# A change to a kernel

A Trainium2 kernel in Tile. Each change is traced through the code before it is run; then its result is given, and at the end why.

## The inputs

From the reference program:

~~~python
kernel_name = 'mk_adj_resnorm_d2_adj_64_15752b'
def setup_inputs(seed: int = 0):
    np.random.seed(seed)
    _w = jnp.asarray
    def _rec_inputs():
        import jax
        import jax.numpy as jnp
        _gk = jax.random.key(seed)
        x = -0.0005207 + 1.001 * jax.random.normal(jax.random.fold_in(_gk, 1), (16, 1024, 64), jnp.float32)
        _w = (1.0 + jnp.arange(1024, dtype=jnp.float32)) ** -0.5
        _w = _w / _w.mean()
        _pij = jnp.clip(0.015625 * _w[:, None] * _w[None, :], 0.0, 1.0)
        _a = jax.random.uniform(jax.random.fold_in(_gk, 2), (1024, 1024)) < _pij
        _a = jnp.logical_or(_a, jnp.swapaxes(_a, -1, -2))
        _a = jnp.logical_or(_a, jnp.eye(1024, dtype=bool))
        _af = _a.astype(jnp.float32)
        _af = _af * jax.random.uniform(jax.random.fold_in(_gk, 3), (1024, 1024), jnp.float32, 0.05, 1)
        adj = _af
        return x, adj
    x, adj = _rec_inputs()
    def _L0_gnn_setup():
        import jax, jax.numpy as jnp
        import numpy as np
        B, N, C_IN, C_OUT = (16, 2048, 64, 64)
        key = jax.random.key(seed)
        ks = jax.random.split(key, 7)
        scale = 1.0 / np.sqrt(C_IN)
        return {'x': jax.random.normal(ks[0], (B, N, C_IN), dtype=jnp.float32), 'adj': jax.random.uniform(ks[1], (N, N), dtype=jnp.float32), 'Wq': jax.random.normal(ks[2], (C_OUT, C_IN), dtype=jnp.float32) * scale, 'bq': jax.random.normal(ks[3], (C_OUT,), dtype=jnp.float32) * scale, 'Wk': jax.random.normal(ks[4], (C_OUT, C_IN), dtype=jnp.float32) * scale, 'bk': jax.random.normal(ks[5], (C_OUT,), dtype=jnp.float32) * scale, 'Wv': jax.random.normal(ks[6], (C_OUT, C_IN), dtype=jnp.float32) * scale}
    _L0_gnn_all = _L0_gnn_setup()
    _L0_gnn_in = {k: v for k, v in _L0_gnn_all.items() if k in ('Wq', 'bq', 'Wk', 'bk', 'Wv', )}
    del _L0_gnn_all
    def _L1_gnn_setup():
        import jax, jax.numpy as jnp
        import numpy as np
        B, N, IN_SIZE, K, OUT = (32, 2048, 64, 2, 64)
        NUM_MATRICES = 2 * K + 1
        key = jax.random.key(seed)
        k1, k2, k3, k4 = jax.random.split(key, 4)
        inputs_and_state = jax.random.normal(k1, (B, N, IN_SIZE), dtype=jnp.float32)
        support0 = jax.random.uniform(k2, (N, N), dtype=jnp.float32) / N
        support1 = jax.random.uniform(k3, (N, N), dtype=jnp.float32) / N
        fan_in, fan_out = (IN_SIZE * NUM_MATRICES, OUT)
        std = 1.414 * np.sqrt(2.0 / (fan_in + fan_out))
        weight = jax.random.normal(k4, (fan_in, fan_out), dtype=jnp.float32) * std
        bias = jnp.zeros((OUT,), dtype=jnp.float32)
        return {'inputs_and_state': inputs_and_state, 'support0': support0, 'support1': support1, 'weight': weight, 'bias': bias}
    _L1_gnn_all = _L1_gnn_setup()
    _L1_gnn_in = {k: v for k, v in _L1_gnn_all.items() if k in ('weight', 'bias', )}
    del _L1_gnn_all
    return {
        "x": x,
        "adj": adj,
        "L0_gnn_Wq": _L0_gnn_in["Wq"],
        "L0_gnn_bq": _L0_gnn_in["bq"],
        "L0_gnn_Wk": _L0_gnn_in["Wk"],
        "L0_gnn_bk": _L0_gnn_in["bk"],
        "L0_gnn_Wv": _L0_gnn_in["Wv"],
        "L1_gnn_weight": _L1_gnn_in["weight"],
        "L1_gnn_bias": _L1_gnn_in["bias"],
    }
~~~

## The kernel

This version passes the check below. Parts that the changes do not touch are left out, as marked.

~~~python
from contextlib import ExitStack
import concourse.bass as bass
import concourse.tile as tile
from concourse import mybir
from concourse.bass import ts
from concourse.masks import make_identity
from concourse._compat import with_exitstack
FP = mybir.dt.float32
AF = mybir.ActivationFunctionType
ALU = mybir.AluOpType
AX = mybir.AxisListType
@with_exitstack
def gnn_kernel(
    ctx: ExitStack,
    tc: tile.TileContext,
    x: bass.AP,
    adjT: bass.AP,
    wqT: bass.AP,
    bq: bass.AP,
    wkT: bass.AP,
    bk: bass.AP,
    wvT: bass.AP,
# ... lines 23 to 25 left out
):
    nc = tc.nc
    N, B, C = out.shape
    P = 128
    K8 = N // P
    NP = B // 2
    HP = NP // 2
    H = 512
    G = 16
    EPS = 1e-5
    WARM = 7
    assert 2 * C == P and N == 2 * H and B * C == 2 * H and 2 * K8 == G and B == G
    const = ctx.enter_context(tc.tile_pool(name="const", bufs=1))
    big = ctx.enter_context(tc.tile_pool(name="big", bufs=1))
    small = ctx.enter_context(tc.tile_pool(name="small", bufs=4))
    att = ctx.enter_context(tc.tile_pool(name="att", bufs=2))
    psum = ExitStack()
    pf, pacc, psc = (
        to.enter_context(tc.tile_pool(name=name, bufs=bufs, space=bass.MemoryType.PSUM))
        for to, name, bufs in ((ctx, "pf", 2), (ctx, "pacc", 1), (psum, "psc", 2))
    )
    dram = ctx.enter_context(tc.tile_pool(name="dram", bufs=2, space=bass.MemoryType.DRAM))
    ctx.enter_context(tc.manual_schedule())
    half = [slice(j * C, (j + 1) * C) for j in range(2)]
    def f_tile(name):
        return pf.tile([P, H], FP, tag="f", name=name)
    def sc_tile(name):
        return psc.tile([P, N], FP, tag="sc", name=name)
    xs = big.tile([P, NP, K8, P], FP, tag="xs", name="xs")
    aT = big.tile([P, K8, N], FP, tag="aT", name="aT")
    g2 = const.tile([P, P], FP, tag="g2", name="g2")
    nc.vector.memset(g2, 0.0)
    early = att.tile([P, N], FP, tag="oT", name="early", bufs=1)
    wqk = early[0:C, 0:128].rearrange("p (s c) -> p s c", s=2)
    w1s = early[:, 256:576].rearrange("p (s c) -> p s c", s=5)
    wv2 = const.tile([P, P], FP, tag="wv2", name="wv2")
    nc.vector.memset(wv2, 0.0)
    bks = const.tile([C, 1], FP, tag="bks", name="bks")
    b1r = const.tile([1, C], FP, tag="b1r", name="b1r")
    a_in = adjT.rearrange("(k p) i -> p k i", p=P)
    x_in = x.rearrange("p q k b c -> p q k (b c)")
    def load_x(pairs, ks):
        nc.sync.dma_start(xs[:, pairs, ks], x_in[:, pairs, ks])
    def load_a(ks, r):
        nc.sync.dma_start(aT[:, ks, ts(r, H)], a_in[:, ks, ts(r, H)])
    first = slice(0, 2)
# ... lines 72 to 91 left out
    for _ in range(WARM):
        nc.tensor.matmul(idle[:, 0:P], g2, g2, start=True, stop=True)
    ident = const.tile([P, P], FP, tag="ident", name="ident")
    make_identity(nc, ident)
    expo = const.tile([P, G], FP, tag="expo", name="expo")
    nc.vector.memset(expo, -0.5)
    ones = const.tile([1, P], FP, tag="ones", name="ones")
    nc.vector.memset(ones, 1.0)
    def centred(w):
        rows, n, _ = w.shape
        s = small.tile([P, n], FP, tag="cs", name="cs")
        nc.vector.tensor_reduce(s[0:rows], w, AX.X, ALU.add)
        nc.vector.scalar_tensor_tensor(
            w, s[0:rows, :, None].to_broadcast([rows, n, C]), -1.0 / C, w, op0=ALU.mult, op1=ALU.add
        )
    w3 = const.tile([P, 3, C], FP, tag="w3", name="w3")
    w24 = const.tile([P, C], FP, tag="w24", name="w24")
    def value_weights():
        for j in range(2):
            centred(wv2[half[j], None, half[j]])
    def mix_weights():
        nc.vector.tensor_add(w24, w1s[:, 2], w1s[:, 4])
        nc.vector.tensor_scalar(w3[:, 0], w24, 2.0, None, op0=ALU.mult)
        nc.vector.tensor_add(w3[:, 1], w1s[:, 1], w1s[:, 3])
        nc.vector.tensor_sub(w3[:, 2], w1s[:, 0], w24)
        for j in range(2):
            nc.vector.tensor_add(w3[half[j], 2], w3[half[j], 2], ident[half[j], half[j]])
        centred(w3)
    UY = big.tile([P, K8, 2 * H], FP, tag="uy", name="UY")
    XB = big.tile([P, K8, 2 * H], FP, tag="xb", name="XB")
    K4 = K8 // 2
    Q = H // 2
    S = big.tile([P, 3, K4, H], FP, tag="s", name="S")
    def a_block(r, c):
        return aT[:, K4 * c : K4 * (c + 1), H * r : H * (r + 1)]
    SIDE = {
        1: a_block(0, 0), 2: a_block(0, 1), 3: S[:, 2], 4: a_block(1, 1),
        5: S[:, 0], 6: S[:, 1], 7: a_block(1, 0),
    }
    def sums_of_adj(*which):
        for n in which:
            out, x, y, op = {
                3: (SIDE[7], SIDE[1], SIDE[7], ALU.subtract),
                2: (SIDE[6], SIDE[4], SIDE[7], ALU.subtract),
                1: (SIDE[5], SIDE[6], SIDE[1], ALU.add),
                4: (SIDE[3], SIDE[2], SIDE[6], ALU.subtract),
            }[n]
            nc.vector.tensor_tensor(out, x, y, op)
    def quarter(big_tile, h, r, c):
        t = big_tile[:, K4 * r : K4 * (r + 1), h * H + c * Q : h * H + (c + 1) * Q]
        return t.rearrange("p k (q f) -> p q k f", q=2)
    def x_quarter(h, r, c):
        q = HP * h + 2 * c
        return xs[:, q : q + 2, K4 * r : K4 * (r + 1)]
    def into(big_tile, h):
        def d(r, c, group):
            i = K4 * r + group[0]
            t = big_tile[:, i : i + len(group), h * H + c * Q : h * H + (c + 1) * Q]
            return t.rearrange("p g (q f) -> p g q f", q=2)
        return d
    def into_x(h):
        def d(r, c, group):
            q, i = HP * h + 2 * c, K4 * r + group[0]
            return xs[:, q : q + 2, i : i + len(group)].rearrange("p q g f -> p g q f")
        return d
    def place(t):
        return t.rearrange("p (k q f) -> p q k f", k=K4, q=2)
    FIRST = {
        1: "u=", 2: "00=", 4: "10=", 6: "10+p u+p", 7: "10+p 11=", 5: "11+p u+p", 3: "01=",
    }
    SECOND = {
        1: "u=", 2: "00=", 6: "u+p", 7: "10= 11=", 4: "10+p", 5: "11+p u+p", 3: "01=",
    }
    THIRD = {
# ... lines 166 to 168 left out
    class Hop:
        def __init__(self, b, d, t, u, todo):
            self.b, self.d, self.u, self.todo = b, d, u, todo
            self.side = {1: b(0, 0), 2: b(1, 0), 3: b(1, 1), 4: t[3], 5: t[0], 6: t[1], 7: t[2]}
        def sums(self, *which):
            b, s = self.b, self.side
            for n in which:
                out, x, y = {
                    1: (s[5], b(0, 1), b(0, 0)), 2: (s[6], b(1, 1), s[5]),
                    3: (s[7], s[6], b(0, 0)), 4: (s[4], b(1, 0), s[6]),
                }[n]
                nc.vector.tensor_tensor(out, x, y, ALU.subtract)
        def unit(self, po, n, i, k, split, start):
            for t in range(2 if split else 1):
                w = C if split else P
                j = i * P + t * w
                nc.tensor.matmul(
                    po[t * w : (t + 1) * w], SIDE[n][:, k, j : j + w], self.side[n][:, :, k, :],
                    start=start, stop=True, skip_group_check=True,
                )
        def product(self, po, n, group, split, first=True):
            for g, i in enumerate(group):
                for k in range(K4):
                    self.unit(po[:, ts(g, Q)], n, i, k, split, first and g % 2 == 0 and k == 0)
        def evict(self, po, n, group, copy=nc.vector.tensor_copy):
            po = po[:, 0 : len(group) * Q].rearrange("p (g q f) -> p g q f", q=2, f=P)
            u = self.u[:, group[0] : group[-1] + 1].rearrange("p g (q f) -> p g q f", q=2)
            for op in self.todo[n].split():
                if op == "u=":
                    copy(u, po)
                elif op == "u+p":
                    nc.vector.tensor_tensor(u, po, u, ALU.add)
                else:
                    d = self.d(int(op[0]), int(op[1]), group)
                    x, y = {"=": (po, u), "+p": (po, d), "+u": (u, d)}[op[2:]]
                    nc.vector.tensor_tensor(d, x, y, ALU.add)
    A4 = P // 32
    XT, GT, ACC, PU, OT, SQ, RSTD, X0T, XM = ({} for _ in range(9))
    def by_block(t):
        return t.rearrange("c (k a n) -> c a k n", k=K8, a=A4)
    def by_place(t):
        return t.rearrange("c (a k n) -> c a k n", k=K8, a=A4)
    def rows(p):
        return xs[:, p].rearrange("p k (b c) -> p (k b) c", b=2)
    def xT(p):
        if p not in XT:
            XT[p] = att.tile([P, N], FP, tag="xT", name="xT")
        return XT[p]
    def first_xT(b):
        pt = f_tile("pt")
        for k in range(4):
            nc.tensor.transpose(pt[:, ts(k, P)], xs[:, 0, 4 * b + k], ident)
        return lambda: nc.scalar.activation(
            by_place(xT(0))[:, :, 4 * b : 4 * b + 4],
            pt.rearrange("c (k a n) -> c a k n", k=4, a=A4), AF.Copy,
        )
    def transposed(p, dst):
        t = att.tile([P, N], FP, tag="t", name="blocks", bufs=1)
        nc.vector.transpose(
            t.rearrange("p (b k n) -> p k b n", b=A4, k=K8),
            xs[:, p].rearrange("p k (b n) -> p k b n", b=A4),
        )
        d = dram.tile([P, N], FP, tag="d", name="d")
        nc.sync.dma_start(d, t)
        for b in range(A4):
            nc.sync.dma_start(
                dst[32 * b : 32 * b + 32].rearrange("c (a w) -> c a w", a=A4),
                d.rearrange("(a c) (b w) -> b c a w", a=A4, b=A4)[b],
            )
    def project(p):
        GT[p] = att.tile([P, N], FP, tag="GT", name="GT")
        pq = [f_tile(f"pq{j}") for j in range(2)]
        for b in range(2):
            for j in range(2):
                nc.tensor.matmul(
                    pq[j][half[b]], g2[half[j], half[j]], xT(p)[half[j], ts(b, H)],
                    start=True, stop=True,
                )
        def evict():
            for j in range(2):
                for b in range(2):
                    g = by_block(GT[p])[half[j], 2 * b : 2 * b + 2]
                    q = pq[j][half[b]].rearrange("c (a k n) -> c a k n", a=2, k=K8)
                    if j == 0:
                        nc.vector.tensor_scalar(g, q, gb[half[b]], None, op0=ALU.add)
                    else:
                        nc.scalar.activation(g, q, AF.Identity, bias=gb[half[b]])
        return evict
    def means(p):
        XM[p] = small.tile([P, G], FP, tag="xm", name="xm", bufs=NP)
        nc.vector.tensor_reduce(XM[p], rows(p), AX.X, ALU.add)
        nc.vector.tensor_scalar(XM[p], XM[p], 1.0 / C, None, op0=ALU.mult)
    def centre(p):
        nc.vector.tensor_tensor(
            rows(p), rows(p), XM[p][:, :, None].to_broadcast([P, G, C]), ALU.subtract
        )
    def scores(p, m):
        sc = [sc_tile(f"sc{j}") for j in range(2)]
        for h in range(2):
            for j in range(2):
                nc.tensor.matmul(
                    sc[j][:, ts(h, H)], GT[p][half[j], ts(m, P)], xT(p)[half[j], ts(h, H)],
                    start=True, stop=True,
                )
        return sc
    def exps(p, m, sc):
        sm = small.tile([P, 2], FP, tag="es", name="es")
        es = []
        for j in range(2):
            nm = small.tile([P, 1], FP, tag="nm", name="nm")
            nc.vector.tensor_reduce(nm, sc[j], AX.X, ALU.max, negate=True)
            e = att.tile([P, N], FP, tag="e", name="e", bufs=4)
            nc.scalar.activation(e, sc[j], AF.Exp, bias=nm, accum_out=sm[:, j : j + 1])
            es.append(e)
        PU[p, m] = (es, sm)
    def scaled(p, m):
        es, sm = PU[p, m]
        ri = small.tile([P, 2], FP, tag="ri", name="ri")
        nc.vector.reciprocal(ri, sm)
        us = small.tile([P, 2, C], FP, tag="us", name="us")
        nc.vector.tensor_tensor(
            us, UY[:, m, ts(p, P)].rearrange("p (j c) -> p j c", j=2),
            ri[:, :, None].to_broadcast([P, 2, C]), ALU.mult,
        )
        PU[p, m] = (es, us)
    def weighted(p, m):
        if m == 0:
            ACC[p] = pacc.tile([P, N], FP, tag="acc", name="acc")
        es, us = PU.pop((p, m))
        for h in range(2):
            for j in range(2):
                nc.tensor.matmul(
                    ACC[p][half[j], ts(h, H)], us[:, j], es[j][:, ts(h, H)],
                    start=(m == 0), stop=(m == K8 - 1),
                )
    def attended(p):
        OT[p] = att.tile([P, N], FP, tag="oT", name="oT", bufs=1)
        nc.scalar.activation(by_block(OT[p]), by_place(ACC.pop(p)), AF.Copy)
    def values(p, po=None):
        po = po or [f_tile(f"po{j}") for j in range(2)]
        for k in range(K8):
            for t in range(2):
                for j in range(2):
                    n = k * P + t * C
                    nc.tensor.matmul(
                        po[j][half[t], ts(k, C)], OT[p][half[j], n : n + C], wv2[half[j], half[j]],
                        start=True, stop=True,
                    )
        def add(j):
            r = xs[:, p, :, half[j]]
            nc.vector.tensor_add(r, po[j].rearrange("p (k c) -> p k c", c=C), r)
        return [lambda j=j: add(j) for j in range(2)]
    def inv_std(sq, n):
        var = small.tile([P, n], FP, tag="var", name="var")
        rows_ = var.rearrange("p (s r) -> p s r", s=sq.shape[1]) if len(sq.shape) == 4 else var
        nc.vector.tensor_reduce(rows_, sq, AX.X, ALU.add)
        nc.vector.tensor_scalar(var, var, EPS, None, op0=ALU.add)
        rstd = small.tile([P, n], FP, tag="rstd", name="rstd", bufs=8)
        nc.gpsimd.tensor_tensor(rstd, var, expo[:, 0:n], ALU.pow)
        return rstd
    def squared(p):
        SQ[p] = att.tile([P, G, C], FP, tag="t", name="sq", bufs=1)
        nc.scalar.activation(SQ[p], rows(p), AF.Square, scale=C**-0.5)
    def spread(p):
        RSTD[p] = inv_std(SQ.pop(p), G)
    def normed(p):
        rstd = RSTD.pop(p)[:, :, None].to_broadcast([P, G, C])
        nc.vector.tensor_tensor(rows(p), rows(p), rstd, ALU.mult)
    def x0T(p):
        X0T[p] = att.tile([P, N], FP, tag="oT", name="x0T", bufs=1)
        transposed(p, X0T[p])
    def x0T_in_order(p):
        t = att.tile([P, N], FP, tag="o", name="x0T_k", bufs=1)
        nc.scalar.activation(by_block(t), by_place(X0T[p]), AF.Copy)
        X0T[p] = t
    def mix(p, kk, pm=None):
        pm = pm or [f_tile(f"pm{j}") for j in range(2)]
        pm = [t.rearrange("p (s k c) -> p s k c", s=4, k=2) for t in pm]
        for k in range(2):
            for j in range(2):
                nc.tensor.matmul(
                    pm[j][:, 0:3, k], X0T[p][half[j], ts(kk + k, P)], w3[half[j]],
                    start=True, stop=True,
                )
        def part(dst, j):
            return dst[:, kk : kk + 2, p * P + j * C : p * P + (j + 1) * C]
        def by_scalar():
            for j in range(2):
                nc.scalar.activation(part(UY, j), pm[j][:, 0], AF.Copy)
                nc.scalar.activation(part(XB, j), pm[j][:, 1], AF.Copy)
        def by_vector():
            for j in range(2):
                nc.vector.tensor_tensor(
                    xs[:, p, kk : kk + 2, half[j]], pm[j][:, 2],
                    bias[:, None, :].to_broadcast([P, 2, C]), ALU.add,
                )
        return by_scalar, by_vector
    u = att.tile([P, K4, Q], FP, tag="u", name="u", bufs=1)
    ONE = [(i,) for i in range(K4)]
    ALL = tuple(range(K4))
    t = [quarter(XB, 0, r, c) for r, c in ((0, 1), (0, 0), (1, 0), (1, 1))]
    hop_0 = Hop(lambda r, c: x_quarter(0, r, c), into(UY, 0), t, u, FIRST)
    t = [quarter(XB, 1, r, c) for r in range(2) for c in range(2)]
    hop_1 = Hop(lambda r, c: x_quarter(1, r, c), into(UY, 1), t, u, SECOND)
    def stream(n, places):
        for k in range(K4):
            for i in range(K4):
                hop_0.unit(places[i], n, i, k, False, k == 0 and i % 2 == 0)
# ... lines 377 to 398 left out
    gb = const.tile([P, 1], FP, tag="gb", name="gb")
    nc.vector.tensor_copy(gb, pg[:, C : C + 1])
    bias = const.tile([P, C], FP, tag="bias", name="bias")
    nc.vector.tensor_copy(bias, pg[:, P : P + C])
    hop_0.evict(pu[1], 2, ALL)
    sums_of_adj(3)
    pv = pacc.tile([P, N], FP, tag="acc", name="pv")
    hop_0.product(pv, 4, (0, 1), False)
    project(0)()
    sums_of_adj(2)
    hop_0.product(pv[:, H:], 4, (2, 3), False)
    hop_0.evict(pv, 4, ALL)
    sc = scores(0, 0)
    exps(0, 0, sc)
    y = [[quarter(UY, 0, r, c) for c in range(2)] for r in range(2)]
    hop_z = Hop(lambda r, c: y[r][c], into(XB, 0), (y[0][1], y[1][1], y[0][0], y[1][0]), u, THIRD)
    runs = []
    for hop, orders in (
        (hop_0, (((6, 7), ONE), ((5, 3), ONE))),
        (hop_1, (((1, 2), ONE), ((6, 7, 4), ONE), ((5, 3), ONE))),
        (hop_z, (((1, 2), ONE), ((5, 3), ONE), ((6, 7, 4), ONE))),
    ):
        runs += [(hop, n, g) for order, groups in orders for g in groups for n in order]
    more = {(0, 1), (0, 3), (HP + 1, 3), (HP + 2, 3), (NP - 1, 2), (NP - 1, 3)}
    ahead, behind_all = {}, {
        (0, 0): [lambda: transposed(1, xT(1))], (0, 3): [value_weights], (0, 4): [mix_weights],
        (1, 0): [lambda: hop_1.sums(1)], (1, 5): [lambda: hop_1.sums(2)],
        (2, 0): [lambda: hop_1.sums(4)],
        (HP + 2, 5): [lambda: hop_z.sums(2)], (HP + 2, 6): [lambda: hop_z.sums(3)],
        (HP + 2, 7): [lambda: hop_z.sums(4)],
    }
    ahead.update({
        (0, 1): [lambda: sums_of_adj(1)], (0, 2): [lambda: sums_of_adj(4)],
        (2, 0): [lambda: hop_1.sums(3)], (HP + 1, 4): [lambda: hop_z.sums(1)],
    })
    def later(step, do, p):
        behind_all.setdefault(step, []).append(lambda: do(p))
    for p in range(NP):
        later((p, 4 if p else 5), means, p)
        later((p, 6) if p != HP + 2 else (p + 1, 0), centre, p)
        if p + 1 < NP:
            later((p + 1, 1), spread, p)
            later((p + 1, 2), normed, p)
            later((p + 1, 3), x0T, p)
        if p + 2 < NP:
            later((p, 7), lambda p: transposed(p, xT(p)), p + 2)
    mix_of = {(p, m): (p - 1, 2 * (m - 5)) for p in range(1, NP) for m in (5, 6, 7)}
    mix_of.update({(p, 1): (p - 2, K8 - 2) for p in range(2, NP)})
    for m in (6, 7):
        del mix_of[NP - 1, m]
    def run():
        hop, n, group = runs.pop(0)
        po = f_tile(f"p{n}")
        hop.product(po, n, group, True)
        return lambda: hop.evict(po, n, group)
    late, late_too = [run() for _ in range(2)], []
    for p in range(NP):
        q = p - 1
        for m in range(K8):
            nxt = (p, m + 1) if m + 1 < K8 else (p + 1, 0)
            if nxt[0] < NP:
                sc = scores(*nxt)
            scaled(p, m)
            for evict in late:
                evict()
            late = []
            for do in ahead.get((p, m), ()):
                do()
            if m == 1 and p:
                squared(q)
            if m == 5 and p:
                x0T_in_order(q)
            behind = late_too + [run()]
            late_too = []
            weighted(p, m)
            if nxt[0] < NP:
                exps(*nxt, sc)
            for evict in behind:
                evict()
            for do in behind_all.get((p, m), ()):
                do()
            if m == K8 - 1:
                attended(p)
            if (p, m) in more:
                (late_too if m == 1 else late).append(run())
            if m == 0 and p:
                late += values(q)
            if m == 2 and p + 1 < NP:
                late.append(project(p + 1))
            if (p, m) in mix_of:
                late += mix(*mix_of[p, m])
    assert not runs
    for evict in late:
        evict()
    STEPS = (1, 2, 7, 5, 6, 4, 3)
    CHAIN = {6: 1, 3: 5, 4: 7}
    TO = {1: ("00",), 2: ("00",), 5: ("11",), 6: ("01", "10", "11"), 7: ("11",), 3: ("01",), 4: ("10",)}
    FRESH = {(1, "00"), (7, "11"), (6, "01"), (6, "10")}
    q = NP - 1
    for_pool, for_vector = [], []
    def behind(pool=2, vector=1):
        for _ in range(min(vector, len(for_vector))):
            for_vector.pop(0)()
        for _ in range(min(pool, len(for_pool))):
            for_pool.pop(0)()
    def product(po, a, b, start):
        for g in range(2):
            for k in range(a.shape[1]):
                nc.tensor.matmul(
                    po[:, ts(g, b.shape[1] * P)], a[:, k, ts(g, P)], b[:, :, k, :],
                    start=start and g == 0 and k == 0, stop=True, skip_group_check=True,
                )
    def step(po, n, a, b, d, fresh=False, to=TO):
        product(po, a, b, n not in CHAIN)
        n_q = b.shape[1]
        src = po[:, 0 : 2 * n_q * P].rearrange("p (g q f) -> p g q f", q=n_q, f=P)
        for to in to[n]:
# ... lines 516 to 522 left out
    hop_z = Hop(lambda r, c: y1[r][c], None, t, None, None)
    d_z = into(XB, 1)
    held = {}
    TO_Z = {**TO, 5: ("11", "01"), 7: ("11", "10")}
    def z_step(n, g, **kw):
        step(
            held[CHAIN.get(n, n), g], n, SIDE[n][:, :, ts(g, 2 * P)], hop_z.side[n],
            lambda r, c: d_z(r, c, (2 * g, 2 * g + 1)), to=TO_Z,
        )
        behind(**kw)
    def z_block(r, c):
        return XB[:, K4 * r : K4 * (r + 1), ts(c, H)]
    T_F = [UY[:, K4 * r : K4 * (r + 1), ts(c, H)] for r in range(2) for c in range(2)]
    B_F = {
# ... lines 537 to 539 left out
    def sum_of_z(n, k):
        x, y = {
            1: (z_block(0, 1), z_block(0, 0)), 2: (z_block(1, 1), T_F[0]),
            3: (T_F[1], z_block(0, 0)), 4: (z_block(1, 0), T_F[1]),
        }[n]
        x, y, o = (t[:, 2 * k : 2 * k + 2] for t in (x, y, T_F[n - 1]))
        nc.vector.tensor_tensor(o, x, y, ALU.subtract)
    def tiles(*tags):
        return [
            att.tile([P, N], FP, tag=tag, name=f"in_{tag}", bufs={"e": 4, "xT": 2, "GT": 2}.get(tag, 1))
            for tag in tags
        ]
    def blocks_of(t, n):
        return [
            t_[:, ts(j, 2 * n)].rearrange("p (k f) -> p k f", k=2)
            for t_ in t for j in range(N // (2 * n))
        ]
    class Inner:
        def __init__(self, n, b, sa, tb):
            a = {(r, c): SIDE[n][:, 2 * c : 2 * c + 2, ts(r, Q)] for r in range(2) for c in range(2)}
            b = {(r, c): b(r, c) for r in range(2) for c in range(2)}
            self.a = {1: a[0, 0], 2: a[0, 1], 3: sa[3], 4: a[1, 1], 5: sa[0], 6: sa[1], 7: sa[2]}
            self.b = {1: b[0, 0], 2: b[1, 0], 3: b[1, 1], 4: tb[3], 5: tb[0], 6: tb[1], 7: tb[2]}
            sub, add = ALU.subtract, ALU.add
            self.of_a = (
                (sa[2], a[0, 0], a[1, 0], sub), (sa[1], a[1, 1], sa[2], sub),
                (sa[0], sa[1], a[0, 0], add), (sa[3], a[0, 1], sa[1], sub),
            )
            self.of_b = (
                (tb[0], b[0, 1], b[0, 0], sub), (tb[1], b[1, 1], tb[0], sub),
                (tb[2], tb[1], b[0, 0], sub), (tb[3], b[1, 0], tb[1], sub),
            )
        @staticmethod
        def sums(which, engine=nc.gpsimd):
            return [lambda x=x: engine.tensor_tensor(*x) for x in which]
        def step(self, n, four_banks, d, fresh=False):
            i = {1: 0, 2: 1, 7: 2, 5: 3}[CHAIN.get(n, n)]
            b = self.b[n].rearrange("p k (q f) -> p q k f", f=P)
            step(four_banks[i], n, self.a[n], b, d, fresh)
    def of_full(n, tags):
        t = tiles(*tags)
        return Inner(
            n, lambda r, c: B_F[n][:, 2 * r : 2 * r + 2, ts(c, Q)],
            blocks_of(t[:2], Q), blocks_of(t[2:], Q),
        )
    def of_z(n, sa, tb):
        return Inner(n, lambda r, c: hop_z.side[n][:, c, 2 * r : 2 * r + 2], sa, tb)
    def in_z(r, c):
        def d(r_, c_):
            k, f = K4 * r + 2 * r_, H + Q * c + P * c_
            return XB[:, k : k + 2, f : f + P].rearrange("p g (q f) -> p g q f", q=1)
        return d
    def own(c):
        t = [att.tile([P, 2, K4, P], FP, tag="e", name=f"own{c}", bufs=4) for c in range(2)]
        return t, lambda r, c: t[c][:, :, 2 * r : 2 * r + 2].rearrange("p q g f -> p g q f")
    def in_x(r, c):
        def d(r_, c_):
            p, k = HP * c + 2 * c_, K4 * r + 2 * r_
            return xs[:, p : p + 2, k : k + 2].rearrange("p q g f -> p g q f")
        return d
    def added(t, r, c):
        def do(j):
            p = HP * c + 2 * j
            nc.gpsimd.dma_start(xs[:, p : p + 2, K4 * r : K4 * (r + 1)], t[j], accum_op=ALU.add)
        return [lambda j=j: do(j) for j in range(2)]
    count = [0]
    class Norm:
        def __init__(self, k, nk, p, n, fast=True):
            self.k, self.nk, self.p, self.n, self.fast = k, nk, p, n, fast
        def square(self):
# ... lines 610 to 617 left out
        def variance(self):
            self.rstd = inv_std(self.sq, self.nk * 2 * self.n)
# ... lines 620 to 637 left out
    W = SIDE[1].rearrange("p k (q f) -> p k q f", f=P)
    def d_w(r, c):
        return W[:, 2 * r : 2 * r + 2, 2 * c : 2 * c + 2]
    def add_w(c, i):
        x_ = xs[:, HP * c : HP * (c + 1), K4 + i : K4 + i + 2]
        w_ = W[:, i : i + 2].rearrange("p k q f -> p q k f")
        nc.vector.tensor_tensor(x_, w_, x_, ALU.add)
    psum.close()
    pw = ctx.enter_context(tc.tile_pool(name="pw", bufs=4, space=bass.MemoryType.PSUM))
    w = [pw.tile([P, H], FP, tag="w", name=f"w{i}") for i in range(4)]
    wide = pacc.tile([P, N], FP, tag="acc", name="wide")
    held.update({
        (1, 0): wide[:, 0:H], (1, 1): wide[:, H:], (2, 0): w[0], (2, 1): w[3],
        (5, 0): w[1], (5, 1): w[0], (7, 0): w[3], (7, 1): w[2],
    })
    X, Y = ("xT", "xT", "GT", "GT"), ("o", "t", "oT", "u")
    one = of_full(1, X)
    (a3, a2, a1, a4), of_b = one.of_a, one.of_b
    for_vector += one.sums((a3, *of_b[:3], a2, a1, of_b[3], a4), nc.vector)
    for evict in mix(q - 1, 2):
        evict()
    z_step(2, 0, vector=2)
    for evict in values(q, w[1:3]):
        evict()
    squared(q)
    z_step(1, 0, vector=2)
    for evict in mix(q - 1, K8 - 4):
        evict()
    spread(q)
    z_step(2, 1, vector=2)
    for evict in mix(q - 1, K8 - 2):
        evict()
    normed(q)
    x0T(q)
    for do in for_vector:
        do()
    for_vector.clear()
    U, d_u = own(0)
    for i, n in enumerate(STEPS):
        one.step(n, w, d_u, True)
        behind()
        if i == 4:
            x0T_in_order(q)
    for kk, banks in (0, None), (2, (w[1], w[0])):
        for evict in mix(q, kk, banks):
            evict()
    hop_z.sums(1)
    V, d_v = own(1)
    t = [v.rearrange("p q k f -> p (q k f)") for v in V]
    z3 = of_z(
        3, blocks_of(t, Q),
        [SIDE[1][:, k, 0:Q].rearrange("p (k f) -> p k f", k=2) for k in range(K4)],
    )
    t = tiles(*X[:3])
    z4 = of_z(4, blocks_of(t[:2], Q), blocks_of(t[2:], P))
    for do in added(U, 0, 0) + z3.sums(z3.of_a) + z4.sums(z4.of_a):
        do()
    z_step(1, 1)
    for evict in mix(q, K8 - 4):
        evict()
    z_step(5, 0)
    for evict in mix(q, K8 - 2):
        evict()
    hop_z.sums(2)
    z_step(5, 1)
    hop_z.sums(3, 4)
    two = of_full(2, Y)
    for do in (
        z3.sums(z3.of_b) + z4.sums(z4.of_b) + two.sums(two.of_a) + two.sums(two.of_b)
    ):
        do()
# ... lines 709 to 711 left out
    turn = [f_tile(f"w{i}") for i in (4, 5)] + [w[i] for i in (1, 0, 3, 2)]
    def next_banks(n):
        b = turn[:n]
        turn[:] = turn[n:] + b
        return b
# ... lines 717 to 760 left out
        po = next_banks(1)[0][:, 0 : cols.stop - cols.start]
# ... lines 762 to 770 left out
    late = [Norm(k, 2, HP, HP, fast) for k, fast in ((4, False), (6, False), (0, True), (2, True))]
# ... lines 772 to 774 left out
    for do in added(U, 1, 0):
# ... lines 776 to 805 left out
_OUTS = [((1024, 16, 64), "float32")]
def kernel(**inputs):
# ... lines 808 to 826 left out
    arrays, args = {}, []
    for name, v in laid.items():
        v = _np.ascontiguousarray(v)
        arrays[f"in_{name}_dram"] = v
        args.append(nc.dram_tensor(f"in_{name}_dram", v.shape, _mybir.dt.from_np(v.dtype), kind="ExternalInput").ap())
    for i, (shape, dtype) in enumerate(_OUTS):
        dt = _mybir.dt.from_np(_np.dtype(dtype))
        args.append(nc.dram_tensor(f"out_{i}_dram", shape, dt, kind="ExternalOutput").ap())
# ... lines 835 to 840 left out
~~~

## The check

Each version is built for the chip and then run in the instruction-level simulator with its race detector on. The run must end, and the outputs must be finite and agree with the reference within bounds. A version can fail by a data race, a semaphore race, a deadlock, NaN or inf, wrong values, a read of memory that it has not written, or a refusal by the build. The simulator fills memory that was never written with NaN and refuses most reads of bytes that still belong to an earlier tile. Tile gives a tile its slot at its first write; tiles of one tag take their slots in the order in which the code first writes them, while other ready work may be reordered; a deadlock over slots is found when the kernel is built. The race detector takes semaphore waits and drains, with what follows from them, as order. Queue order serves between TensorE's matmuls and transposes, except in the row-tile case below; on another engine it does not order a compute instruction's write after an earlier compute instruction's read, whatever the distance. It also counts as data races, when nothing orders them, two engines on one PSUM bank and 32-partition quadrant, reads included; two matmuls from different row tiles of one tiling mode into one bank and quadrant; and two Pool instructions in which different Q7 cores both read or both write the same 16 partitions, the cores being counted from each operand's start partition. A wait on an engine's compute instruction covers its earlier compute instructions. Most reads of SBUF or PSUM bytes last written under another tensor's name are refused, padding included.

## Change 1, to the kernel above

~~~diff
--- before.py
+++ after.py
@@ -42,13 +42,19 @@
     psum = ExitStack()
     pf, pacc, psc = (
         to.enter_context(tc.tile_pool(name=name, bufs=bufs, space=bass.MemoryType.PSUM))
-        for to, name, bufs in ((ctx, "pf", 2), (ctx, "pacc", 1), (psum, "psc", 2))
+        for to, name, bufs in ((ctx, "pf", 1), (ctx, "pacc", 1), (psum, "psc", 2))
     )
     dram = ctx.enter_context(tc.tile_pool(name="dram", bufs=2, space=bass.MemoryType.DRAM))
     ctx.enter_context(tc.manual_schedule())
     half = [slice(j * C, (j + 1) * C) for j in range(2)]
+    f_last = [1]
+    def next_tag():
+        f_last[0] = 1 - f_last[0]
+        return f"f{f_last[0]}"
     def f_tile(name):
-        return pf.tile([P, H], FP, tag="f", name=name)
+        return pf.tile([P, H], FP, tag=next_tag(), name=name)
+    def f_other(name):
+        return pf.tile([P, H], FP, tag=f"f{1 - f_last[0]}", name=name)
     def sc_tile(name):
         return psc.tile([P, N], FP, tag="sc", name=name)
     xs = big.tile([P, NP, K8, P], FP, tag="xs", name="xs")
@@ -186,6 +192,14 @@
                     po[t * w : (t + 1) * w], SIDE[n][:, k, j : j + w], self.side[n][:, :, k, :],
                     start=start, stop=True, skip_group_check=True,
                 )
+        def quadrants(self, po, n, i, t, ks):
+            for k in ks:
+                for c in range(2):
+                    nc.tensor.matmul(
+                        po[half[c]], SIDE[n][half[t], k, i * P + c * C : i * P + (c + 1) * C],
+                        self.side[n][half[t], :, k, :],
+                        start=t == 0 and k == 0, stop=True, skip_group_check=True,
+                    )
         def product(self, po, n, group, split, first=True):
             for g, i in enumerate(group):
                 for k in range(K4):
@@ -235,25 +249,27 @@
                 dst[32 * b : 32 * b + 32].rearrange("c (a w) -> c a w", a=A4),
                 d.rearrange("(a c) (b w) -> b c a w", a=A4, b=A4)[b],
             )
-    def project(p):
-        GT[p] = att.tile([P, N], FP, tag="GT", name="GT")
-        pq = [f_tile(f"pq{j}") for j in range(2)]
+    def project(p, j, pq):
+        if j == 0:
+            GT[p] = att.tile([P, N], FP, tag="GT", name="GT")
         for b in range(2):
-            for j in range(2):
-                nc.tensor.matmul(
-                    pq[j][half[b]], g2[half[j], half[j]], xT(p)[half[j], ts(b, H)],
-                    start=True, stop=True,
-                )
-        def evict():
-            for j in range(2):
-                for b in range(2):
-                    g = by_block(GT[p])[half[j], 2 * b : 2 * b + 2]
-                    q = pq[j][half[b]].rearrange("c (a k n) -> c a k n", a=2, k=K8)
-                    if j == 0:
-                        nc.vector.tensor_scalar(g, q, gb[half[b]], None, op0=ALU.add)
-                    else:
-                        nc.scalar.activation(g, q, AF.Identity, bias=gb[half[b]])
-        return evict
+            nc.tensor.matmul(
+                pq[half[b]], g2[half[j], half[j]], xT(p)[half[j], ts(b, H)], start=True, stop=True
+            )
+        def by_scalar():
+            for b in range(2):
+                put(nc.scalar, b)
+        def by_vector():
+            for b in range(2):
+                put(nc.vector, b)
+        def put(engine, b):
+            g = by_block(GT[p])[half[j], 2 * b : 2 * b + 2]
+            q = pq[half[b]].rearrange("c (a k n) -> c a k n", a=2, k=K8)
+            if engine is nc.vector:
+                nc.vector.tensor_scalar(g, q, gb[half[b]], None, op0=ALU.add)
+            else:
+                nc.scalar.activation(g, q, AF.Identity, bias=gb[half[b]])
+        return (None, by_vector) if j == 0 else (by_scalar, None)
     def means(p):
         XM[p] = small.tile([P, G], FP, tag="xm", name="xm", bufs=NP)
         nc.vector.tensor_reduce(XM[p], rows(p), AX.X, ALU.add)
@@ -262,25 +278,21 @@
         nc.vector.tensor_tensor(
             rows(p), rows(p), XM[p][:, :, None].to_broadcast([P, G, C]), ALU.subtract
         )
-    def scores(p, m):
-        sc = [sc_tile(f"sc{j}") for j in range(2)]
-        for h in range(2):
-            for j in range(2):
-                nc.tensor.matmul(
-                    sc[j][:, ts(h, H)], GT[p][half[j], ts(m, P)], xT(p)[half[j], ts(h, H)],
-                    start=True, stop=True,
-                )
-        return sc
-    def exps(p, m, sc):
-        sm = small.tile([P, 2], FP, tag="es", name="es")
-        es = []
-        for j in range(2):
-            nm = small.tile([P, 1], FP, tag="nm", name="nm")
-            nc.vector.tensor_reduce(nm, sc[j], AX.X, ALU.max, negate=True)
-            e = att.tile([P, N], FP, tag="e", name="e", bufs=4)
-            nc.scalar.activation(e, sc[j], AF.Exp, bias=nm, accum_out=sm[:, j : j + 1])
-            es.append(e)
-        PU[p, m] = (es, sm)
+    def scores(sc, p, m, j, h):
+        for c in range(2):
+            nc.tensor.matmul(
+                sc[half[c], ts(h, H)], GT[p][half[j], m * P + c * C : m * P + (c + 1) * C],
+                xT(p)[half[j], ts(h, H)], start=True, stop=True,
+            )
+    def exps(p, m, j, sc):
+        if j == 0:
+            PU[p, m] = ([], small.tile([P, 2], FP, tag="es", name="es"))
+        es, sm = PU[p, m]
+        nm = small.tile([P, 1], FP, tag="nm", name="nm")
+        nc.vector.tensor_reduce(nm, sc, AX.X, ALU.max, negate=True)
+        e = att.tile([P, N], FP, tag="e", name="e", bufs=4)
+        nc.scalar.activation(e, sc, AF.Exp, bias=nm, accum_out=sm[:, j : j + 1])
+        es.append(e)
     def scaled(p, m):
         es, sm = PU[p, m]
         ri = small.tile([P, 2], FP, tag="ri", name="ri")
@@ -291,33 +303,30 @@
             ri[:, :, None].to_broadcast([P, 2, C]), ALU.mult,
         )
         PU[p, m] = (es, us)
-    def weighted(p, m):
-        if m == 0:
-            ACC[p] = pacc.tile([P, N], FP, tag="acc", name="acc")
-        es, us = PU.pop((p, m))
-        for h in range(2):
-            for j in range(2):
-                nc.tensor.matmul(
-                    ACC[p][half[j], ts(h, H)], us[:, j], es[j][:, ts(h, H)],
-                    start=(m == 0), stop=(m == K8 - 1),
-                )
+    def weighted(p, m, t, h):
+        if h == 0:
+            ACC[p] = pacc.tile([P, N], FP, tag="acc", name=f"acc{t}")
+        es, us = PU[p, m]
+        for j in range(2):
+            nc.tensor.matmul(
+                ACC[p][half[j], ts(h, H)], us[half[t], j], es[j][half[t], ts(h, H)],
+                start=m == 0 and t == 0, stop=m == K8 - 1, skip_group_check=True,
+            )
     def attended(p):
         OT[p] = att.tile([P, N], FP, tag="oT", name="oT", bufs=1)
         nc.scalar.activation(by_block(OT[p]), by_place(ACC.pop(p)), AF.Copy)
-    def values(p, po=None):
-        po = po or [f_tile(f"po{j}") for j in range(2)]
+    def values(p, j, po):
         for k in range(K8):
             for t in range(2):
-                for j in range(2):
-                    n = k * P + t * C
-                    nc.tensor.matmul(
-                        po[j][half[t], ts(k, C)], OT[p][half[j], n : n + C], wv2[half[j], half[j]],
-                        start=True, stop=True,
-                    )
-        def add(j):
+                n = k * P + t * C
+                nc.tensor.matmul(
+                    po[half[t], ts(k, C)], OT[p][half[j], n : n + C], wv2[half[j], half[j]],
+                    start=True, stop=True,
+                )
+        def add():
             r = xs[:, p, :, half[j]]
-            nc.vector.tensor_add(r, po[j].rearrange("p (k c) -> p k c", c=C), r)
-        return [lambda j=j: add(j) for j in range(2)]
+            nc.vector.tensor_add(r, po.rearrange("p (k c) -> p k c", c=C), r)
+        return None, add
     def inv_std(sq, n):
         var = small.tile([P, n], FP, tag="var", name="var")
         rows_ = var.rearrange("p (s r) -> p s r", s=sq.shape[1]) if len(sq.shape) == 4 else var
@@ -341,28 +350,30 @@
         t = att.tile([P, N], FP, tag="o", name="x0T_k", bufs=1)
         nc.scalar.activation(by_block(t), by_place(X0T[p]), AF.Copy)
         X0T[p] = t
-    def mix(p, kk, pm=None):
-        pm = pm or [f_tile(f"pm{j}") for j in range(2)]
-        pm = [t.rearrange("p (s k c) -> p s k c", s=4, k=2) for t in pm]
+    def mix(p, kk, j, pm):
+        pm = pm.rearrange("p (s k c) -> p s k c", s=4, k=2)
         for k in range(2):
-            for j in range(2):
+            for c in range(2):
+                n = (kk + k) * P + c * C
                 nc.tensor.matmul(
-                    pm[j][:, 0:3, k], X0T[p][half[j], ts(kk + k, P)], w3[half[j]],
+                    pm[half[c], 0:3, k], X0T[p][half[j], n : n + C], w3[half[j]],
                     start=True, stop=True,
                 )
-        def part(dst, j):
+        def part(dst):
             return dst[:, kk : kk + 2, p * P + j * C : p * P + (j + 1) * C]
         def by_scalar():
-            for j in range(2):
-                nc.scalar.activation(part(UY, j), pm[j][:, 0], AF.Copy)
-                nc.scalar.activation(part(XB, j), pm[j][:, 1], AF.Copy)
+            nc.scalar.activation(part(UY), pm[:, 0], AF.Copy)
+            nc.scalar.activation(part(XB), pm[:, 1], AF.Copy)
         def by_vector():
-            for j in range(2):
-                nc.vector.tensor_tensor(
-                    xs[:, p, kk : kk + 2, half[j]], pm[j][:, 2],
-                    bias[:, None, :].to_broadcast([P, 2, C]), ALU.add,
-                )
+            nc.vector.tensor_tensor(
+                xs[:, p, kk : kk + 2, half[j]], pm[:, 2],
+                bias[:, None, :].to_broadcast([P, 2, C]), ALU.add,
+            )
         return by_scalar, by_vector
+    def both(what, *args, banks=None):
+        banks = banks or [f_tile(f"both{j}") for j in range(2)]
+        evict = [what(*args, j, banks[j]) for j in range(2)]
+        return [do for turn in zip(*evict) for do in turn if do]
     u = att.tile([P, K4, Q], FP, tag="u", name="u", bufs=1)
     ONE = [(i,) for i in range(K4)]
     ALL = tuple(range(K4))
@@ -404,92 +415,155 @@
     sums_of_adj(3)
     pv = pacc.tile([P, N], FP, tag="acc", name="pv")
     hop_0.product(pv, 4, (0, 1), False)
-    project(0)()
+    for do in both(project, 0):
+        do()
     sums_of_adj(2)
     hop_0.product(pv[:, H:], 4, (2, 3), False)
     hop_0.evict(pv, 4, ALL)
-    sc = scores(0, 0)
-    exps(0, 0, sc)
+    sc = [sc_tile(f"sc{j}") for j in range(2)]
+    for h in range(2):
+        for j in range(2):
+            scores(sc[j], 0, 0, j, h)
+    for j in range(2):
+        exps(0, 0, j, sc[j])
     y = [[quarter(UY, 0, r, c) for c in range(2)] for r in range(2)]
     hop_z = Hop(lambda r, c: y[r][c], into(XB, 0), (y[0][1], y[1][1], y[0][0], y[1][0]), u, THIRD)
     runs = []
     for hop, orders in (
         (hop_0, (((6, 7), ONE), ((5, 3), ONE))),
         (hop_1, (((1, 2), ONE), ((6, 7, 4), ONE), ((5, 3), ONE))),
-        (hop_z, (((1, 2), ONE), ((5, 3), ONE), ((6, 7, 4), ONE))),
+        (hop_z, (((1, 2), ONE), ((3,), ONE), ((5,), ONE), ((6, 7, 4), ONE))),
     ):
         runs += [(hop, n, g) for order, groups in orders for g in groups for n in order]
-    more = {(0, 1), (0, 3), (HP + 1, 3), (HP + 2, 3), (NP - 1, 2), (NP - 1, 3)}
-    ahead, behind_all = {}, {
-        (0, 0): [lambda: transposed(1, xT(1))], (0, 3): [value_weights], (0, 4): [mix_weights],
-        (1, 0): [lambda: hop_1.sums(1)], (1, 5): [lambda: hop_1.sums(2)],
-        (2, 0): [lambda: hop_1.sums(4)],
-        (HP + 2, 5): [lambda: hop_z.sums(2)], (HP + 2, 6): [lambda: hop_z.sums(3)],
-        (HP + 2, 7): [lambda: hop_z.sums(4)],
-    }
-    ahead.update({
-        (0, 1): [lambda: sums_of_adj(1)], (0, 2): [lambda: sums_of_adj(4)],
-        (2, 0): [lambda: hop_1.sums(3)], (HP + 1, 4): [lambda: hop_z.sums(1)],
-    })
-    def later(step, do, p):
-        behind_all.setdefault(step, []).append(lambda: do(p))
+    two_runs = {(0, 1), (0, 2), (1, 0), (HP, 5), (HP + 1, 5), (HP + 1, 6)}
+    first_gap, second_gap = {}, {}
+    def at(gap, step, do, *args):
+        gap.setdefault(step, []).append(lambda: do(*args))
+    at(second_gap, (0, 0), lambda: transposed(1, xT(1)))
+    at(first_gap, (0, 1), sums_of_adj, 1)
+    at(first_gap, (0, 2), sums_of_adj, 4)
+    at(second_gap, (0, 3), value_weights)
+    at(second_gap, (0, 5), mix_weights)
+    for step, n in ((1, 0), 1), ((1, 1), 2), ((1, 6), 4), ((2, 1), 3):
+        at(second_gap, step, hop_1.sums, n)
+    for step, n in ((HP + 1, 1), 1), ((HP + 2, 0), 2), ((HP + 2, 1), 3), ((HP + 2, 5), 4):
+        at(second_gap, step, hop_z.sums, n)
     for p in range(NP):
-        later((p, 4 if p else 5), means, p)
-        later((p, 6) if p != HP + 2 else (p + 1, 0), centre, p)
+        at(second_gap, (p, 5 if p != HP + 2 else 6), means, p)
+        if p in (HP + 1, NP - 1):
+            at(second_gap, (p, 6), centre, p)
+        else:
+            at(first_gap, (p + 1, 0), centre, p)
         if p + 1 < NP:
-            later((p + 1, 1), spread, p)
-            later((p + 1, 2), normed, p)
-            later((p + 1, 3), x0T, p)
+            at(second_gap, (p + 1, 2), spread, p)
+            at(second_gap, (p + 1, 3), normed, p)
+            at(first_gap, (p + 1, 4), x0T, p)
         if p + 2 < NP:
-            later((p, 7), lambda p: transposed(p, xT(p)), p + 2)
-    mix_of = {(p, m): (p - 1, 2 * (m - 5)) for p in range(1, NP) for m in (5, 6, 7)}
-    mix_of.update({(p, 1): (p - 2, K8 - 2) for p in range(2, NP)})
-    for m in (6, 7):
-        del mix_of[NP - 1, m]
-    def run():
+            at(second_gap, (p, 7), lambda p: transposed(p, xT(p)), p + 2)
+    small_of = {(p, 1): (values, p - 1) for p in range(1, NP)}
+    small_of.update({(p, 4): (project, p + 1) for p in range(NP - 1)})
+    for p in range(NP - 2):
+        for i, step in enumerate(((p + 1, 7), (p + 2, 0), (p + 2, 2), (p + 2, 3))):
+            small_of[step] = (mix, p, 2 * i)
+    class Run:
+        def __init__(self):
+            self.hop, self.n, self.group = runs.pop(0)
+            self.tag = None
+        def part(self, t, i):
+            if i == 0:
+                self.tag = self.tag or next_tag()
+                self.po = pf.tile([P, H], FP, tag=self.tag, name=f"p{self.n}_{t}")
+            self.hop.quadrants(self.po[:, 0:Q], self.n, self.group[0], t, (2 * i, 2 * i + 1))
+        def evict(self):
+            self.hop.evict(self.po[:, 0:Q], self.n, self.group)
+    def whole_run():
         hop, n, group = runs.pop(0)
         po = f_tile(f"p{n}")
         hop.product(po, n, group, True)
         return lambda: hop.evict(po, n, group)
-    late, late_too = [run() for _ in range(2)], []
+    late = [whole_run() for _ in range(2)]
+    tail, before = None, None
     for p in range(NP):
         q = p - 1
         for m in range(K8):
+            if (p, m) == (NP - 1, K8 - 1):
+                break
             nxt = (p, m + 1) if m + 1 < K8 else (p + 1, 0)
-            if nxt[0] < NP:
-                sc = scores(*nxt)
+            sc = sc_tile("sc0")
+            scores(sc, *nxt, 0, 0)
+            if tail:
+                tail.part(1, 1)
+                tail.evict()
+            scores(sc, *nxt, 0, 1)
+            if before:
+                weighted(*before, 1, 0)
             scaled(p, m)
             for evict in late:
                 evict()
             late = []
-            for do in ahead.get((p, m), ()):
+            if m == 2 and p:
+                squared(q)
+            if m == 6 and p:
+                x0T_in_order(q)
+            todo = [Run() for _ in range(2 if (p, m) in two_runs else 1)]
+            todo[0].part(0, 0)
+            if before:
+                weighted(*before, 1, 1)
+                if m == 0:
+                    attended(q)
+                PU.pop(before)
+            what = small_of.get((p, m))
+            evict = (None, None)
+            if what:
+                evict = what[0](*what[1:], 0, f_other("small0"))
+            sc1 = sc_tile("sc1")
+            scores(sc1, *nxt, 1, 0)
+            if evict[0]:
+                evict[0]()
+            exps(*nxt, 0, sc)
+            if evict[1]:
+                evict[1]()
+            for do in first_gap.get((p, m), ()):
                 do()
-            if m == 1 and p:
-                squared(q)
-            if m == 5 and p:
-                x0T_in_order(q)
-            behind = late_too + [run()]
-            late_too = []
-            weighted(p, m)
-            if nxt[0] < NP:
-                exps(*nxt, sc)
-            for evict in behind:
-                evict()
-            for do in behind_all.get((p, m), ()):
+            todo[0].part(0, 1)
+            scores(sc1, *nxt, 1, 1)
+            exps(*nxt, 1, sc1)
+            for i in range(2):
+                if len(todo) > 1:
+                    todo[1].part(0, i)
+                    if i:
+                        todo[0].part(1, 0)
+            if what:
+                evict = what[0](*what[1:], 1, f_other("small1"))
+                for do in evict:
+                    if do:
+                        do()
+            weighted(p, m, 0, 0)
+            if len(todo) > 1:
+                todo[0].part(1, 1)
+                todo[0].evict()
+            weighted(p, m, 0, 1)
+            todo[-1].part(1, 0)
+            for do in second_gap.get((p, m), ()):
                 do()
-            if m == K8 - 1:
-                attended(p)
-            if (p, m) in more:
-                (late_too if m == 1 else late).append(run())
-            if m == 0 and p:
-                late += values(q)
-            if m == 2 and p + 1 < NP:
-                late.append(project(p + 1))
-            if (p, m) in mix_of:
-                late += mix(*mix_of[p, m])
+            tail, before = todo[-1], (p, m)
+    tail.part(1, 1)
+    tail.evict()
+    scaled(NP - 1, K8 - 1)
+    for h in range(2):
+        weighted(*before, 1, h)
+    evict = whole_run()
+    es, us = PU.pop((NP - 1, K8 - 1))
+    ACC[NP - 1] = pacc.tile([P, N], FP, tag="acc", name="acc")
+    for h in range(2):
+        for j in range(2):
+            nc.tensor.matmul(
+                ACC[NP - 1][half[j], ts(h, H)], us[:, j], es[j][:, ts(h, H)],
+                start=False, stop=True, skip_group_check=True,
+            )
+    attended(NP - 1)
+    evict()
     assert not runs
-    for evict in late:
-        evict()
     STEPS = (1, 2, 7, 5, 6, 4, 3)
     CHAIN = {6: 1, 3: 5, 4: 7}
     TO = {1: ("00",), 2: ("00",), 5: ("11",), 6: ("01", "10", "11"), 7: ("11",), 3: ("01",), 4: ("10",)}
@@ -654,18 +728,18 @@
     one = of_full(1, X)
     (a3, a2, a1, a4), of_b = one.of_a, one.of_b
     for_vector += one.sums((a3, *of_b[:3], a2, a1, of_b[3], a4), nc.vector)
-    for evict in mix(q - 1, 2):
+    for evict in both(mix, q - 1, 0) + both(mix, q - 1, 2, banks=w[1:3]):
         evict()
     z_step(2, 0, vector=2)
-    for evict in values(q, w[1:3]):
+    for evict in both(values, q, banks=w[1:3]):
         evict()
     squared(q)
     z_step(1, 0, vector=2)
-    for evict in mix(q - 1, K8 - 4):
+    for evict in both(mix, q - 1, K8 - 4):
         evict()
     spread(q)
     z_step(2, 1, vector=2)
-    for evict in mix(q - 1, K8 - 2):
+    for evict in both(mix, q - 1, K8 - 2):
         evict()
     normed(q)
     x0T(q)
@@ -679,7 +753,7 @@
         if i == 4:
             x0T_in_order(q)
     for kk, banks in (0, None), (2, (w[1], w[0])):
-        for evict in mix(q, kk, banks):
+        for evict in both(mix, q, kk, banks=banks):
             evict()
     hop_z.sums(1)
     V, d_v = own(1)
@@ -693,10 +767,10 @@
     for do in added(U, 0, 0) + z3.sums(z3.of_a) + z4.sums(z4.of_a):
         do()
     z_step(1, 1)
-    for evict in mix(q, K8 - 4):
+    for evict in both(mix, q, K8 - 4):
         evict()
     z_step(5, 0)
-    for evict in mix(q, K8 - 2):
+    for evict in both(mix, q, K8 - 2):
         evict()
     hop_z.sums(2)
     z_step(5, 1)
~~~

### Trace

1. The hunks, in the diff's order.
- Pools: `pf` goes from one tag with 2 buffers to tags `f0` and `f1` with 1 buffer each. `next_tag` toggles; `f_other` takes the tag not used last.
- `Hop.quadrants`: K=64, M=64 matmuls from row tile `half[t]` into `po[half[c]]`.
- `project`, `scores`, `exps`, `values` and `mix` are split by j. `weighted` is split by row half t and bank h, with a new `ACC` tile when `h == 0`.
- `both` runs j=0 and j=1 on two banks.
- Main loop: new order of the hop_z runs, new gap tables, class `Run`, deferred `tail` and `before`, and an epilogue for (7,7).
- Tail: `both(mix, ...)` and `both(values, ...)`, with an extra `mix(q-1, 0)` and use of `w[1:3]`.

2. PSUM space. `f0` + `f1` = 2 banks, `acc` [128,1024] fp32 = 2 banks, `sc` 2 × 2 = 4 banks. The total is 8, as before. After `psum.close()`, `pw` takes 4.

3. Run count. hop_0 has 16, hop_1 has 8+12+8 = 28, hop_z has 8+4+4+12 = 28: 72 in all. Taken: 2 whole runs, 63 iterations (the break is at (7,7)), 6 extra from `two_runs`, 1 final. That is 72, so `assert not runs` holds.

4. Which run falls where. (0,0) takes R2, (0,1) R3-4, (0,2) R5-6, (0,3) R7, (1,0) R12-13. From (1,1) to (4,5) the first is R(5+8p+m), so (4,5) takes R42-43. Then it is R(6+8p+m), giving (5,5) R51-52 and (5,6) R53-54. After that it is R(8+8p+m), giving (6,0) R56 and (7,6) R70. R71 is the epilogue run.

5. Is UY complete when `scaled` reads it? `scaled(0,7)` needs block 10 row 3, which is R6 and R7. R7 starts at (0,3), and `tail.evict()` at (0,4) precedes `scaled`. Pairs 4 and 5 need R16-23 for m<4, done by (2,2), and R24-35 for m≥4, done by (3,6) with its tail. Pairs 6 and 7 need R36-43, done at (4,5) with its tail at (4,6). All arrive in time.

6. Are the adjacency and hop_1 sums in time? `sums_of_adj(1)` at (0,1) and `(4)` at (0,2) precede R8 and R9 at (0,4) and (0,5). The hop_1 sums land at (1,0), (1,1), (1,6) and (2,1). R24 (side 6) is at (2,3), R25 (side 7) at (2,4), R26 (side 4) at (2,5). As a hop_1 operand, the raw xs of pairs 4 to 7 are last read by R43, while `centre(4)` is at (5,0).

7. The in-place hop_z sums are the sharp spot: `hop_z.sums(2)` overwrites y11, which is also side 3. R52-55 are exactly the four product-3 runs. R55 begins at (5,7), and its `tail.part(1, 1)` runs at the start of (6,0), before the second gap holding `sums(2)`. `sums(3)` overwrites y00 at (6,1), after R50 read it as side 1. `sums(4)` at (6,5) follows R51 and precedes R62 at (6,6). `sums(1)` at (5,1) needs rows 0-3 of pair 3: `mix(3,0)` at (4,7) and `mix(3,2)` at (5,0). R52 needs rows 4-7 of pair 3, written at (5,2) and (5,3). Everything agrees.

8. Does moving product 3 before 5 suit the `THIRD` ops? Those lines are left out. If 5 adds straight to its destinations, the order commutes; if 3 used a `u` changed by 5, values would be wrong. The printed lines do not show the latter.

9. Elementwise chain of pair q during p=q+1: centre (p,0), values (p,1), squared and spread (p,2), normed (p,3), x0T (p,4), x0T_in_order (p,6), mix (p,7), then (p+1,0), (p+1,2), (p+1,3). Means of q are at (q,5), or (6,6) for q=6. For q=5, means at (5,5) precede centre at (5,6). `mix` for 6 is in the tail with kk = 0, 2, 4, 6. No chunk is missing.

10. SBUF slots. `oT`: OT[q] is written at (p,0) and read at (p,1); x0T takes the slot at (p,4) and is last read at (p,6); the next OT comes at (p+1,0). `early` is last read by `mix_weights` at (0,5), before OT[0] at (1,0). `o`: written (p,6), last read (p+1,3), next write (p+1,6). `e` with 4: the new one in `exps(*nxt, 0, sc)` replaces the first of `before`, whose last reader `weighted(*before, 1, 1)` is printed earlier. `GT`: project(p+1) at (p,4) replaces GT[p-1], last read in (p-1,6). xT(p+2) at (p,7) replaces xT(p), last read in (p,6). No cycle.

11. PSUM tags in the loop. A run takes tag a; `f_other` takes b, whose previous run was evicted at the iteration's head. small0 is evicted before small1 is written, and small1 before the next run takes b. In a two-run iteration both tags are live, but (0,1), (0,2), (1,0), (4,5), (5,5) and (5,6) have no `small_of` entry. Initial f tiles in lines 72-91 and 377-398 are left out; their strict alternation cannot be tested.

12. Row tiles. `part(0, ·)` writes the bank from row tile 0 and `part(1, ·)` from row tile 64. The Trainium skill's PSUM page says different row tiles may not access one bank at once, and TensorE queue order is not enough. What orders them? In a one-run iteration without small work, TensorE issues part(0,1), scores(sc1, h=1), weighted(0,0), weighted(0,1), part(1,0). Their cross-engine operands (us, es of m) come from earlier work, so no incidental wait covers part(0,1).

13. The line that bears on it is `self.po = pf.tile([P, H], FP, tag=self.tag, ...)` at `i == 0`, once for each t. The t=1 tile takes the only slot of that tag, so its first write depends on release of the t=0 tile, and the release depends on all its accessors. That is a dependency on completion of the earlier matmuls rather than two writes within one tile. `weighted` does the same through `if h == 0`, for t=0 → t=1 and t=1 → the next t=0; h=1 uses the same tile after h=0. If a release between two TensorE instructions yielded no wait, this would be a race; the release rule speaks of all accessors.

14. Does accumulation survive the rename? With one buffer the address is the same. `start=t == 0 and k == 0` clears then writes on `half[c]`, so all 256 columns have bits set. t=1 has `start=False` and adds. Nothing else writes that bank between, by step 11. The evict reads `po[:, 0:Q]`, fully written under the t=1 name; `attended` reads an ACC whose last name was written over both h and both j. The (7,7) matmuls at K=128 use `start=False` into a new tile and cover all of it. An accumulating matmul has no PSUM read operand, so the name rule is not plainly met.

15. Other row tiles. sc0 and sc1 alternate between two slots, so each slot keeps one j and has readers between uses. small0 and small1 share a bank, but eviction lies between. `both` uses separate banks. In the tail, w[1] gets j=0 from mix and then j=0 from values, w[2] gets j=1 both times, and the mix evicts lie between.

16. Operands. In `quadrants` both inputs start at partition 0 or 64, and the output at 0 or 64. N is 2·128 = 256. `mix` writes 192 columns per matmul inside one bank and `values` 64. GpSimd gains no PSUM operand. `zip(*evict)` with None entries is filtered by `if do`.

17. Epilogue. tail R70 is finished and evicted, `scaled(7,7)` uses the pair from `exps` at (7,6), `weighted((7,6),1,h)` opens its tile at h=0, and the popped PU (7,7) exists. R71 takes the other f tag and is evicted after `attended`.

18. Weighing. All printed counts, sums and slots close. The riskiest access is part(1,0) into the bank just written by row tile 0, closed by the fresh one-buffer tile in `part`. The remaining doubts are that release wait, accumulation across names, and the left-out `THIRD` and initial f tiles. The forecast is a pass, with a data race as the main alternative.

Verdict before the run: it passes the check (chance of passing: 67 in 100).

### Result

The version read memory that it had not written, or went out of bounds.

~~~text
RuntimeError: Attempt to read data for psum tensor p6_1_320 (id: 19) accessed memory that's potentially conflicting with
  - p6_0_292 (line 475, id: 16)
~~~

## Trying a fix

The message says that a read for `p6_1_320` (id 19) touched bytes conflicting with `p6_0_292` (line 475, id 16). At (0,0) `Run` takes product 6. `part(0, 0)` opens `p6_0`; `part(1, 0)` opens `p6_1` in the same one-buffer slot, through the changed `if i == 0:`. Its matmuls have `start=False`, so each adds to, and hence reads, sums written under the first name. `weighted` under `if h == 0:` and the epilogue's new `ACC[NP - 1]` repeat the slip. This repair keeps one tile per sum, yet has to order row tile 64 behind row tile 0, which queue order does not. A VectorE read of one column per bank supplies both waits and needs no bank; a second tile per sum would need PSUM that is full.

~~~diff
--- before.py
+++ after.py
@@ -304,13 +304,18 @@
         )
         PU[p, m] = (es, us)
+    def settle(column):
+        seen = small.tile([P, 1], FP, tag="nm", name="seen")
+        nc.vector.tensor_copy(seen, column)
     def weighted(p, m, t, h):
-        if h == 0:
-            ACC[p] = pacc.tile([P, N], FP, tag="acc", name=f"acc{t}")
+        if m == 0 and t == 0 and h == 0:
+            ACC[p] = pacc.tile([P, N], FP, tag="acc", name="acc")
         es, us = PU[p, m]
         for j in range(2):
             nc.tensor.matmul(
                 ACC[p][half[j], ts(h, H)], us[half[t], j], es[j][half[t], ts(h, H)],
-                start=m == 0 and t == 0, stop=m == K8 - 1, skip_group_check=True,
+                start=m == 0 and t == 0, stop=True, skip_group_check=True,
             )
+        if (m, t) != (K8 - 1, 1):
+            settle(ACC[p][:, h * H : h * H + 1])
     def attended(p):
         OT[p] = att.tile([P, N], FP, tag="oT", name="oT", bufs=1)
@@ -471,8 +476,10 @@
             self.tag = None
         def part(self, t, i):
-            if i == 0:
-                self.tag = self.tag or next_tag()
-                self.po = pf.tile([P, H], FP, tag=self.tag, name=f"p{self.n}_{t}")
+            if t == 0 and i == 0:
+                self.tag = next_tag()
+                self.po = pf.tile([P, H], FP, tag=self.tag, name=f"p{self.n}")
             self.hop.quadrants(self.po[:, 0:Q], self.n, self.group[0], t, (2 * i, 2 * i + 1))
+            if (t, i) == (0, 1):
+                settle(self.po[:, 0:1])
         def evict(self):
             self.hop.evict(self.po[:, 0:Q], self.n, self.group)
@@ -555,5 +562,4 @@
     evict = whole_run()
     es, us = PU.pop((NP - 1, K8 - 1))
-    ACC[NP - 1] = pacc.tile([P, N], FP, tag="acc", name="acc")
     for h in range(2):
         for j in range(2):
~~~

Every sum now keeps one name. The one-column read waits for the last row-tile-0 matmul, and the first row-tile-64 matmul on that bank waits for the read; `weighted` does this per bank in both directions. The scratch shares tag `nm`, so SBUF does not grow, and all waits point backwards in the code. Left over are the unseen `THIRD` with product 3 moved before 5, the initial f tiles, and whether a mid-sum read is accepted. Chance of passing: 70 in 100.

The patched version passed the check.

The run confirms one tile per sum, with a `VectorE` read between row tiles; on a chip the patched version was not run. The patch cures the fault: reads in one tile, waits between row tiles. It gives up part of the interleaving, since a row-tile change on a bank now also waits behind earlier VectorE work. The single names and the waits were tested together, so the pass does not show by itself that the waits were needed; the first run stopped at the name rule and reported no race. With `THIRD` left out, the new order of product 3 passed as well.

## Why change 1 failed

The check's rule decides: most reads of SBUF or PSUM bytes last written under another tensor's name are refused, and an accumulating matmul counts as such a read. Before the change each product and each `ACC` sum used one tile and all 128 rows, so for these sums neither names nor row tiles came up. For this read only the checker objects: the Trainium skill's PSUM page says the bits belong to physical PSUM and aliasing tensors share them, so the name alone would not break the sum. Unordered writes from two row tiles into one bank and quadrant are a separate hazard that a chip can meet.

The trace in hindsight. Step 14 went wrong. It saw the renamed tile and the same address, then closed with "An accumulating matmul has no PSUM read operand, so the name rule is not plainly met." It took only an explicit operand for a read. An add needs the old value, so `start=False`, the set bits and the check's name rule together forecast a refusal. Step 14 also passed the renamed `ACC` tiles.

Step 13 took the new tile as the closing line for row-tile order; under the name rule it was the faulty line. It rested that order on the tile's release; step 18 repeated it with "closed by the fresh one-buffer tile". The patched version relies on neither: it keeps the tile and puts a waited VectorE read between the row tiles. Step 12, which asked what orders them, holds, and so does the run numbering of steps 3 and 4.

To carry over. When a change splits a PSUM accumulation over several tile objects, treat each matmul with `start=False` as a read of the earlier value wherever the written-bits are set, and check that those bytes were written under the same tile's name, even if a one-buffer pool gives the same address.
